# A change to a kernel

A Trainium2 kernel in raw Bass. Each change is traced through the code before it is run; then its result is given, and at the end why.

## The inputs

From the reference program:

~~~python
kernel_name = 'mk_decoder_postln_d2_seqx_r4_91c077'
~~~

The reference program's inputs, by name, type and shape:

~~~text
x: float32 [8, 256, 512]
ctx_2048: float32 [8, 256, 512]
mask_BxSxS2_ff0: float32 [8, 256, 256]
L0_attn_Wq: float32 [512, 2048]
L0_attn_Wk: float32 [512, 1024]
L0_attn_Wv: float32 [512, 1024]
L0_attn_Wg: float32 [512, 8]
L0_attn_Wc: float32 [2048, 512]
L0_attn_bc: float32 [512]
L0_ffn_w_router: float32 [512, 128]
L0_ffn_w_gate: float32 [512, 2048]
L0_ffn_w_up: float32 [512, 2048]
L0_ffn_w_down: float32 [256, 512]
L0_ffn_amplitudes: float32 [128, 8, 2]
L0_ffn_expert_scale: float32 [128]
L0_ffn_shared_w_gate: float32 [512, 512]
L0_ffn_shared_w_up: float32 [512, 512]
L0_ffn_shared_w_down: float32 [512, 512]
L1_attn_Wq: float32 [512, 512]
L1_attn_Wk: float32 [128, 512]
L1_attn_Wv: float32 [128, 512]
L1_attn_memory: float32 [128, 128]
L1_attn_memory_norm: float32 [128, 1]
L1_attn_memory_weight: float32 [1]
L1_xattn_wq: float32 [512, 512]
L1_xattn_bq: float32 [512]
L1_xattn_wk: float32 [512, 512]
L1_xattn_bk: float32 [512]
L1_xattn_wv: float32 [512, 512]
L1_xattn_bv: float32 [512]
L1_xattn_wo: float32 [512, 512]
L1_xattn_bo: float32 [512]
L1_ffn_router_w: float32 [8, 512]
L1_ffn_down_w: float32 [8, 16, 512]
L1_ffn_up_w: float32 [8, 512, 16]
~~~

## The kernel

This version passes the check below. Parts that the changes do not touch are left out, as marked.

~~~python
from contextlib import ExitStack
import numpy as np
import concourse.bass as bass
from concourse import mybir
F32 = mybir.dt.float32
F32R = mybir.dt.float32r
BF16 = mybir.dt.bfloat16
I32 = mybir.dt.int32
ALU = mybir.AluOpType
ACTF = mybir.ActivationFunctionType
AX = mybir.AxisListType
NT = 16
NP = 4
KC = 4
# ... lines 15 to 18 left out
        self.sem, self.base, self.by = sem, base, by
    def upto(self, n):
        return self.sem, self.base + n * self.by
class Steps:
    def __init__(self, e, sem):
        self.e, self.sem, self.n = e, sem, 0
# ... lines 25 to 28 left out
class Rooms:
    def __init__(self):
        self.age, self.left, self.held, self.now, self.of = list(range(-8, 0)), [()] * 8, [False] * 8, 0, {}
    def take(self, key, n=1, pack=False):
        starts = [s for s in range(0, 8, n) if not any(self.held[s:s + n])]
        b = min(starts, key=lambda s: (pack and n == 1 and not self.held[s ^ 1], max(self.age[s:s + n])))
        self.of[key] = b, tuple(dict.fromkeys(t for i in range(b, b + n) for t in self.left[i]))
        self.held[b:b + n] = [True] * n
        return b
    def give(self, key, n, *left):
        b = self.of[key][0]
        self.now += 1
        for i in range(b, b + n):
            self.held[i], self.left[i], self.age[i] = False, left, self.now
    def use(self, key, n, *left, pack=False):
        self.take(key, n, pack)
        self.give(key, n, *left)
    def __getitem__(self, key):
        return self.of[key]
class Kit:
    def __init__(self, nc, ctx, d, out):
        self.nc, self.ctx, self.d, self.out = nc, ctx, d, out
        self.sems, self.told, self.rooms = {}, {}, Rooms()
        self.PS = ctx.enter_context(nc.psum_tensor("PS", [128, 8, 512], F32))
        T = lambda name, shape, dt=F32: ctx.enter_context(nc.sbuf_tensor(name, shape, dt))
        self.xN = T("xN", [128, NT, 512])
        self.idF, self.onesF = T("idF", [128, 128]), T("onesF", [128, 128])
# ... lines 56 to 61 left out
        self.consts = self.flag("pool_consts", 1)
# ... lines 63 to 66 left out
    def flag(self, name, n, by=1):
        f = Flag(self.sem(name), self.told.get(name, 0), by)
        self.told[name] = f.base + n * by
        return f
    def dma(self, name, n=1):
        return self.flag(name, n, 16)
    def tensors(self, stack):
        return lambda name, shape, dt=F32: stack.enter_context(self.nc.sbuf_tensor(name, shape, dt))
    def steps(self, e, name):
# ... lines 76 to 78 left out
class Norm:
    def __init__(self, K, tiles, by_act, *after):
        self.K, self.tiles, self.by_act, self.after = K, list(tiles), by_act, after
# ... lines 82 to 88 left out
        K.normed = self.done.upto(n)
    def stats(self, e, step):
        K = self.K
# ... lines 92 to 95 left out
        for i, t in enumerate(self.tiles):
            for w in self.came[i]:
                e.wait_ge(*w)
            e.bn_stats(K.st[:, i, :], K.xN[:, t, :]).then_inc(step.sem, 1)
# ... lines 100 to 108 left out
        K, n = self.K, len(self.tiles)
# ... lines 110 to 112 left out
    def newton(self, e, step, rounds=2):
        K, n = self.K, len(self.tiles)
        for _ in range(rounds):
# ... lines 116 to 118 left out
            step(e.scalar_tensor_tensor(out=K.ny[:, 0:n], in0=K.nb[:, 0:n], scalar=1.5, in1=K.ny[:, 0:n],
                                        op0=ALU.add, op1=ALU.mult))
    def apply_dve(self, e):
        K = self.K
        for i, t in enumerate(self.tiles):
            e.tensor_scalar(K.xN[:, t, :], K.xN[:, t, :], K.mv[:, i, 0:1], K.ny[:, i:i + 1], ALU.subtract,
                            ALU.mult).then_inc(self.done.sem, 1)
    def hand_over(self, e):
        K, n = self.K, len(self.tiles)
        e.scalar_tensor_tensor(out=K.nc_[:, 0:n], in0=K.mv[:, 0:n, 0], scalar=-1.0, in1=K.ny[:, 0:n],
                               op0=ALU.mult, op1=ALU.mult).then_inc(self.ready.sem, 1)
    def all_dve(self, e, step):
        self.stats(e, step)
        self.seed(e, step)
        self.newton(e, step)
        if self.by_act:
            self.hand_over(e)
        else:
            self.apply_dve(e)
    def apply_act(self, e):
        K = self.K
        e.wait_ge(*self.ready.upto(1))
        for i, t in enumerate(self.tiles):
            e.activation(K.xN[:, t, :], K.xN[:, t, :], ACTF.Identity, bias=K.nc_[:, i:i + 1],
                         scale=K.ny[:, i:i + 1]).then_inc(self.done.sem, 1)
def pair3(hi, lo):
    return ((hi[0], hi[1]), (hi[0], lo[1]), (lo[0], hi[1]))
def constants(K):
    def gpsimd(e):
        step = K.steps(e, "pool_step")
        e.memset(K.onesF[:, :], 1.0)
        e.memset(K.onesel[:, :, :], 0.0)
        step(e.memset(K.idF[:, :], 0.0))
        step(e.affine_select(out=K.idF[:, :], in_=K.idF[:, :], compare_op=ALU.not_equal, fill=1.0, base=0,
                             pattern=[[-1, 128]], channel_multiplier=1))
        e.tensor_copy(K.idB[:, :], K.idF[:, :])
        for i in range(4):
            last = e.memset(K.onesel[:, i, i:i + 1], 1.0)
        last.then_inc(K.consts.sem, 1)
    nothing = lambda e: None
    return nothing, nothing, nothing, gpsimd, nothing
def attention0(K):
    nc, d, PS, xN, idF = K.nc, K.d, K.PS, K.xN, K.idF
    N = 8 * NP
    steps = [(g, p) for g in range(8) for p in range(NP)]
# ... lines 164 to 172 stand in the diff
        A = W("A", [128, 2, 3, 128])
        E = W("E", [128, 2, 384])
        sq = W("sq", [128, 2, 384])
        aT = W("aT", [128, 2, 2, 384])
# ... lines 177 to 200 stand in the diff
    s_mm, s_sq, s_at = K.flag("pe_scores", 2 * N), K.flag("act_square", 2 * N), K.flag("dve_powers", 2 * N)
    v_mm, v_act, v_dve = K.flag("pe_values", 4 * NT), K.flag("act_values", 2 * NT), K.flag("dve_values", 2 * NT)
    y_mm, y_out = K.flag("pe_attended", 2 * N), K.flag("dve_attended", 2 * N)
# ... lines 204 to 213 stand in the diff
                R.use(("qk", n, m), 1, k_out.upto(n + 1) if m == 1 else q_out.upto(2 * n + 1 + m // 2))
            for j in (0, 1):
                R.use(("gate", n, j), 1, e_exp.upto(2 * n + j + 1))
        if 2 <= n:
            for i in range(4):
                R.use(("out", n - 2, i), 1, o_add.upto(4 * (n - 2) + i + 1))
        if 1 <= n <= N:
            for j in (0, 1):
# ... lines 222 to 228 stand in the diff
            for j in (0, 1):
                R.use(("s", n, j), 2, s_sq.upto(2 * n + j + 1))
        if 1 <= n <= N:
            for h in (0, 1):
                R.use(("t", n - 1, h), 1, t_lo.upto(2 * (n - 1) + h + 1))
    rooms = dict(R.of)
    for t in range(NT):
# ... lines 236 to 261 stand in the diff
                b, left = rooms["qk", n, m]
                for w in left:
# ... lines 264 to 270 stand in the diff
                                      start=kc == 0 and i == 0, stop=kc == KC - 1 and i == 2)
                mm.then_inc(qk_mm.sem, 1)
# ... lines 273 to 286 left out
        def out(n):
            g, p = steps[n]
            for i in range(4):
# ... lines 290 to 297 left out
                for h in (0, 1):
                    for k, (y, w) in enumerate(pair3((yH, CH), (yL, CL))):
# ... lines 300 to 302 left out
        def attend(n):
            g, p = steps[n]
            for j in (0, 1):
# ... lines 306 to 308 left out
                if j == 0 and p == 0:
                    e.wait_ge(*v_act.upto(8 * (g // 2) + 8))
                    e.wait_ge(*v_dve.upto(8 * (g // 2) + 8))
                e.wait_ge(*s_at.upto(2 * n + j + 1))
                t0 = 4 * p + 2 * j
                v0, v1 = V[:, t0, g % 2, 0:129], V[:, t0 + 1, g % 2, 0:129]
                for h in (0, 1):
                    e.matmul(PS[:, b, 130 * h:130 * h + 129], aT[:, j, h, 0:128], v0, start=True, stop=True,
                             skip_group_check=True)
                for h in (0, 1):
                    e.matmul(PS[:, b + 1, 130 * h:130 * h + 129], aT[:, j, h, 128:256], v0, start=True, stop=False,
                             skip_group_check=True)
                    mm = e.matmul(PS[:, b + 1, 130 * h:130 * h + 129], aT[:, j, h, 256:384], v1, start=False,
# ... lines 322 to 337 stand in the diff
            for j in (0, 1):
                b, left = rooms["s", n, j]
# ... lines 340 to 350 left out
        def turn(n):
            for h in (0, 1):
# ... lines 353 to 355 left out
                for i in range(4):
                    j, tt = i // 2, i % 2
                    if h == 0 and tt == 0:
# ... lines 359 to 364 stand in the diff
            if 2 <= n:
                out(n - 2)
            if 1 <= n <= N:
# ... lines 368 to 396 stand in the diff
                b = rooms["qk", n, m][0]
                if m == 0 and n:
# ... lines 399 to 405 left out
                e.wait_ge(*e_mm.upto(2 * n + j + 1))
                e.activation(E[:, j, :], PS[:, b, 0:384], ACTF.Exp).then_inc(e_exp.sem, 1)
# ... lines 408 to 432 stand in the diff
                    e.activation(CH[:, :, :], gC[:, :, :], ACTF.Copy).then_inc(c_hi.sem, 1)
# ... lines 434 to 440 stand in the diff
                        e.wait_ge(*s_at.upto(2 * n + j))
                    e.wait_ge(*s_mm.upto(2 * n + j + 1))
                    e.activation(sq[:, :, :], PS[:, b:b + 2, 0:384], ACTF.Square, scale=SC).then_inc(s_sq.sem, 1)
            if 1 <= n <= N:
                for h in (0, 1):
                    b = rooms["t", n - 1, h][0]
                    if n > 1:
# ... lines 448 to 483 stand in the diff
                e.wait_ge(*(o_add.upto(4 * (n - 4) + i + 1) if n >= 4 else residual.upto(t + 1)))
                e.wait_ge(*o_mm.upto(4 * n + i + 1))
                e.tensor_tensor(xN[:, t, :], PS[:, b, :], xN[:, t, :], ALU.add).then_inc(o_add.sem, 1)
        def attended(n):
            for j in (0, 1):
# ... lines 489 to 491 left out
                e.wait_ge(*y_mm.upto(2 * n + j + 1))
                y = PS[:, b:b + 2, 0:260].rearrange("p a (h c) -> p a h c", h=2)
                step(e.tensor_scalar(nr[:, :, :, :], y[:, :, :, 128:129], 1e-6, None, ALU.add))
# ... lines 495 to 497 left out
        for n in range(N + 2):
            if n < N:
                if n:
                    e.wait_ge(*s_mm.upto(2 * n))
                e.wait_ge(*qk_mm.upto(3 * n + 2))
# ... lines 503 to 523 stand in the diff
                    e.wait_ge(*s_sq.upto(2 * n + j + 1))
                    e.wait_ge(*e_in.upto(2 * n + j + 1))
                    e.tensor_tensor(aT[:, j, :, :], sq[:, :, :], E[:, j:j + 1, :].broadcast_to([128, 2, 384]),
                                    ALU.mult).then_inc(s_at.sem, 1)
            if 1 <= n <= N:
                for h in (0, 1):
                    b = rooms["t", n - 1, h][0]
                    if n > 1:
                        e.wait_ge(*o_mm.upto(4 * (n - 1)))
# ... lines 533 to 538 stand in the diff
        e.memset(UT[:, :], 1.0)
# ... lines 540 to 543 left out
                        pattern=[[1, 128]], channel_multiplier=-1)
# ... lines 545 to 557 stand in the diff
                for j in (0, 1):
# ... lines 559 to 561 left out
                    e.tensor_scalar(A[:, j, 0, :], MSK[:, :], lg[:, c0:c0 + 1], None, ALU.mult)
                    e.tensor_scalar(A[:, j, 1, :], K.onesF[:, :], lg[:, c1:c1 + 1], None, ALU.mult)
                    e.tensor_scalar(A[:, j, 2, :], MSK[:, :], lg[:, c1:c1 + 1], None, ALU.mult).then_inc(a_in.sem, 1)
# ... lines 565 to 568 left out
                if p == NP - 1 and g + 1 < 8:
                    e.wait_ge(*in_qk.upto(g + 2))
                    e.wait_ge(*qk_hi.upto(g + 2))
                    e.tensor_tensor(QKL[:, :, :], gQK[:, :, :], QKH[:, :, :].bitcast(F32),
                                    ALU.subtract).then_inc(qk_lo.sem, 1)
            if n < NP:
# ... lines 575 to 577 left out
                for i in range(4 * n, 4 * n + 4):
                    e.tensor_tensor(xN[:, i, :], xN[:, i, :], bc[:, :], ALU.add).then_inc(residual.sem, 1)
            if 2 <= n:
                g2, p2 = steps[n - 2]
                if p2 == NP - 1 and g2 + 1 < 8:
                    e.wait_ge(*in_c.upto(g2 + 2))
                    e.wait_ge(*c_hi.upto(g2 + 2))
                    e.tensor_tensor(CL[:, :, :], gC[:, :, :], CH[:, :, :].bitcast(F32),
                                    ALU.subtract).then_inc(c_lo.sem, 1)
# ... lines 587 to 606 stand in the diff
            if n < N:
# ... lines 608 to 616 stand in the diff
                if p2 == NP - 1 and g2 + 1 < 8:
                    e.wait_ge(*c_hi.upto(g2 + 1))
                    e.wait_ge(*c_lo.upto(g2 + 1))
                    e.dma_start(gC[:, :, :], d["Wc"][g2 + 1]).then_inc(in_c.sem, 16)
            if n < N:
# ... lines 622 to 629 stand in the diff
    nc, d, PS, xN, idF = K.nc, K.d, K.PS, K.xN, K.idF
    J, U = 8, 2
    ends, came = K.ends, list(K.tx)
    SC = 32.0 ** -0.5
    with ExitStack() as ph:
        W = K.tensors(ph)
# ... lines 636 to 640 left out
        V = [W(f"cV{i}", [128, 2, 512]) for i in range(3)]
# ... lines 642 to 652 left out
    for j in range(J):
# ... lines 654 to 658 left out
        for i in range(8):
            if U == 2 or i % 2 == 0:
                put(base + i - 1, 0, "scores", j, i // (U // 2))
            put(base + i, 1, "soft", j, i)
# ... lines 663 to 674 left out
    in_c, in_v = [K.dma("dma_x%d" % y, 4) for y in (0, 1)], [K.dma("dma_ctx_v%d" % z, 3 - z // 2) for z in range(3)]
# ... lines 676 to 685 left out
    R = K.rooms = Rooms()
    R.take("scores", 4)
    norms = {}
# ... lines 689 to 708 left out
    norms[7] = Norm(K, range(12, 16), True)
    rooms = dict(R.of)
    K.rooms = Rooms()
    spans = ((0, 128), (128, 384))
    def tensor(e):
        for w in ends:
            e.wait_ge(*w)
        e.wait_ge(*K.consts.upto(1))
        for what, j, i in plan:
# ... lines 718 to 752 left out
            elif what == "pv":
# ... lines 754 to 758 left out
                e.wait_ge(*in_v[j % 3].upto(j // 3 + 1))
# ... lines 760 to 816 left out
        step = K.steps(e, "dve_step")
# ... lines 818 to 874 left out
    def gpsimd(e):
        for w in ends:
            e.wait_ge(*w)
        step = K.steps(e, "pool_step")
# ... lines 879 to 883 left out
        for what, j, i in plan:
            y = j % 2
            if what == "context":
                if j >= 2:
                    e.wait_ge(*s_in.upto(16 // U * (j - 1)))
                e.wait_ge(*in_c[y].upto(j // 2 + 1))
                e.tensor_copy(KH[y][:, :, :], cst[y][:, :, :]).then_inc(k_hi.sem, 1)
                e.wait_ge(*k_hi.upto(j + 1))
                e.tensor_tensor(KL[y][:, :, :], cst[y][:, :, :], KH[y][:, :, :].bitcast(F32),
                                ALU.subtract).then_inc(k_lo.sem, 1)
            elif what == "quotient":
# ... lines 895 to 897 left out
                e.tensor_tensor(xN[:, 2 * j + i, :], oN[:, i, :], xN[:, 2 * j + i, :], ALU.add).then_inc(added.sem, 1)
    def sync(e):
        for w in ends:
            e.wait_ge(*w)
        for j in (0, 1):
            e.dma_start(cst[j][:, :, :], d["cT"][:, :, 256 * j:256 * j + 256]).then_inc(in_c[j].sem, 16)
            e.dma_start(V[j][:, :, :], d["c"][:, 2 * j:2 * j + 2, :]).then_inc(in_v[j].sem, 16)
        for j in range(2, J):
            e.wait_ge(*k_lo.upto(j - 1))
            e.dma_start(cst[j % 2][:, :, :], d["cT"][:, :, 256 * j:256 * j + 256]).then_inc(in_c[j % 2].sem, 16)
            if j >= 3:
                e.wait_ge(*a_mm.upto(4 * j - 8))
            e.dma_start(V[j % 3][:, :, :], d["c"][:, 2 * j:2 * j + 2, :]).then_inc(in_v[j % 3].sem, 16)
    K.ends = (n_mm.upto(2 * J), a_out.upto(4 * J), n_out.upto(2 * J), added.upto(2 * J), n_rec.upto(J))
    return tensor, scalar, vector, gpsimd, sync
def experts0(K):
    nc, d, PS, xN, idF = K.nc, K.d, K.PS, K.xN, K.idF
    ends, came = K.ends, list(K.tx)
    with ExitStack() as ph:
        W = K.tensors(ph)
        XH, XL = W("bXH", [128, KC, 2048], F32R), W("bXL", [128, KC, 2048], F32R)
# ... lines 919 to 948 left out
    x_mm, x_hi, x_lo = K.flag("pe_turned", 16), K.flag("act_x_hi", 16), K.flag("dve_x_lo", 16)
# ... lines 950 to 960 left out
    R = K.rooms
# ... lines 962 to 982 left out
        K.tx[t] = (o_add.upto(t + 1),)
    rooms = dict(R.of)
    K.rooms = Rooms()
    norms = [Norm(K, range(4 * p, 4 * p + 4), True) for p in range(NP)]
    def tensor(e):
        for w in ends:
            e.wait_ge(*w)
        def tile(n):
# ... lines 991 to 997 left out
            if k == 0 and t % 4 == 0:
                e.wait_ge(*x_lo.upto(t + 4))
# ... lines 1000 to 1004 left out
        for what, p in seq:
# ... lines 1006 to 1017 left out
            elif what == "route":
# ... lines 1019 to 1023 left out
                e.wait_ge(*x_lo.upto(4 * p + 4))
# ... lines 1025 to 1096 left out
    def scalar(e):
# ... lines 1098 to 1114 left out
        for what, p in seq:
            if what == "turn":
                for kc in range(KC):
                    e.wait_ge(*x_mm.upto(4 * p + kc + 1))
                    e.activation(XH[:, kc, 512 * p:512 * p + 512], PS[:, rooms["turn", p, kc][0], :],
                                 ACTF.Copy).then_inc(x_hi.sem, 1)
# ... lines 1121 to 1163 left out
    def vector(e):
        for w in ends:
            e.wait_ge(*w)
        step = K.steps(e, "dve_step")
# ... lines 1168 to 1175 left out
        e.tensor_tensor(rL, sg[1][:, :, 0:128], rH.bitcast(F32), ALU.subtract).then_inc(r_lo.sem, 1)
# ... lines 1177 to 1187 left out
        for what, p in seq:
            if what == "turn":
                for kc in range(KC):
                    c = slice(512 * p, 512 * p + 512)
                    e.wait_ge(*x_hi.upto(4 * p + kc + 1))
                    e.tensor_tensor(XL[:, kc, c], PS[:, rooms["turn", p, kc][0], :], XH[:, kc, c].bitcast(F32),
                                    ALU.subtract).then_inc(x_lo.sem, 1)
            elif what == "choose":
# ... lines 1196 to 1201 left out
                e.tensor_tensor(pq[:, :, :], lgt, rm[:, :, :].broadcast_to([128, 4, 128]),
                                ALU.subtract).then_inc(c_in.sem, 1)
# ... lines 1204 to 1239 left out
        for t in range(NT):
# ... lines 1241 to 1244 left out
            e.tensor_tensor(tL[:, 0:2, :], PS[:, b, 0:256].rearrange("p (a c) -> p a c", a=2),
                            tH[:, 0:2, :].bitcast(F32), ALU.subtract).then_inc(u_lo.sem, 1)
            e.wait_ge(*u_hi.upto(2 * t + 2))
            e.tensor_tensor(tL[:, 2:6, :], PS[:, b + 1, :].rearrange("p (a c) -> p a c", a=4),
                            tH[:, 2:6, :].bitcast(F32), ALU.subtract).then_inc(u_lo.sem, 1)
# ... lines 1250 to 1254 left out
            e.tensor_tensor(xN[:, t, :], PS[:, rooms["out", t][0], :], xN[:, t, :], ALU.add).then_inc(o_add.sem, 1)
            if t % 4 == 3:
                norms[t // 4].all_dve(e, step)
    def gpsimd(e):
        for w in ends:
            e.wait_ge(*w)
        def split_w(k):
            e.wait_ge(*w_hi.upto(k + 1))
            e.tensor_tensor(WL[k % 2][:, :, :], sg[k % 2][:, :, :], WH[k % 2][:, :, :].bitcast(F32),
                            ALU.subtract).then_inc(w_lo.sem, 1)
# ... lines 1265 to 1267 left out
        for k in range(1, 8):
            if k <= 3:
                e.wait_ge(*d_hi.upto(k))
                e.tensor_tensor(DL[:, 2 * k - 2:2 * k, :], sg[k % 2][:, 0:2, :],
                                DH[:, 2 * k - 2:2 * k, :].bitcast(F32), ALU.subtract).then_inc(d_lo.sem, 1)
# ... lines 1273 to 1300 left out
    K.ends = (o_mm.upto(NT), u_hi.upto(2 * NT), o_add.upto(NT), t_add.upto(7 * NT), w_lo.upto(10))
    return tensor, scalar, vector, gpsimd, sync
def attention1(K):
    nc, d, PS, xN, idF = K.nc, K.d, K.PS, K.xN, K.idF
    J, B = 16, 8
    ends, came = K.ends, list(K.tx)
    with ExitStack() as ph:
        W = K.tensors(ph)
        WH, WL = W("aWH", [128, KC, 768], F32R), W("aWL", [128, KC, 768], F32R)
        PT = W("aPT", [128, 8, 2, 512])
        XH = [W(f"aXH{i}", [128, KC, 256], F32R) for i in range(2)]
        XL = [W(f"aXL{i}", [128, KC, 256], F32R) for i in range(2)]
# ... lines 1313 to 1319 left out
        V = [W(f"aV{i}", [128, 2, 8, 32]) for i in range(3)]
# ... lines 1321 to 1353 left out
    x_mm, x_hi, x_lo = K.flag("pe_turned", B), K.flag("act_x_hi", B), K.flag("dve_x_lo", B)
    k_mm, k_hi, k_lo = K.flag("pe_keys", B), K.flag("act_k_hi", B), K.flag("dve_k_lo", B)
    u_mm, v_in = K.flag("pe_project", B), K.flag("dve_values", B)
    v_mm, v_out = K.flag("pe_values", B), K.flag("act_values", B)
# ... lines 1358 to 1369 left out
    R = K.rooms
    norms = {}
# ... lines 1372 to 1402 left out
    norms[15] = Norm(K, (14, 15), True)
    rooms = dict(R.of)
    K.rooms = Rooms()
# ... lines 1406 to 1528 left out
    def scalar(e):
# ... lines 1530 to 1536 left out
        for what, j, i in plan:
# ... lines 1538 to 1551 left out
            elif what == "query":
                src = PS[:, rooms["query", j, i][0], 0:256]
# ... lines 1554 to 1594 left out
        step = K.steps(e, "dve_step")
# ... lines 1596 to 1625 left out
                e.tensor_copy(vT[:, :], PS[:, rooms["value", bt][0], 0:256]).then_inc(v_in.sem, 1)
# ... lines 1627 to 1669 left out
    def gpsimd(e):
# ... lines 1671 to 1680 left out
        for what, j, i in plan:
# ... lines 1682 to 1699 left out
            elif what in ("memory", "fin"):
                e.wait_ge(*(e_out if what == "memory" else f_out).upto(j + 1))
                for q in (0, 1):
                    t, before = 2 * bt + q, nth[what, j, q][1]
                    c = slice(256 * mp, 256 * mp + 256)
                    src = (am[:, q, :, :].rearrange("p a c -> p (a c)") if what == "memory" else
# ... lines 1706 to 1753 left out
    K.ends = (f_mm.upto(J), p_out.upto(2 * J), f_out.upto(J), added.upto(4 * J))
    return tensor, scalar, vector, gpsimd, sync
def cross1(K):
    nc, d, PS, xN, idF = K.nc, K.d, K.PS, K.xN, K.idF
    J, U = 8, 4
    ends, came = K.ends, list(K.tx)
    INV = float(np.float32(1.0 / np.sqrt(32)))
    with ExitStack() as ph:
        W = K.tensors(ph)
# ... lines 1763 to 1766 left out
        XH = [W(f"xXH{i}", [128, KC, 256], F32R) for i in range(2)]
        XL = [W(f"xXL{i}", [128, KC, 256], F32R) for i in range(2)]
        KH = [W(f"xKH{i}", [128, 4, 256], F32R) for i in range(2)]
        KL = [W(f"xKL{i}", [128, 4, 256], F32R) for i in range(2)]
        V = W("xV", [128, 2, 2, 512])
# ... lines 1772 to 1839 left out
    in_w, in_v, in_q, in_o = K.dma("dma_first"), K.dma("dma_v_weights"), K.dma("dma_xwq"), K.dma("dma_xwo")
    in_b, in_c = K.dma("dma_biases", 4), [K.dma("dma_x%d" % y, 4) for y in (0, 1)]
# ... lines 1842 to 1847 left out
    x_hi, x_lo = K.flag("act_x_hi", J), K.flag("pool_x_lo", J)
    k_mm, k_hi, k_lo = K.flag("pe_keys", 4 * J), K.flag("act_k_hi", 4 * J), K.flag("dve_k_lo", 4 * J)
    v_mm, v_out = K.flag("pe_values", 2 * J), K.flag("dve_values", 2 * J)
# ... lines 1851 to 1861 left out
    R = K.rooms
    R.take("scores", 4)
    norms = {}
# ... lines 1865 to 1917 left out
    norms[7] = Norm(K, range(12, 16), True)
    rooms = dict(R.of)
    K.rooms = Rooms()
# ... lines 1921 to 2141 left out
    def vector(e):
        for w in ends:
            e.wait_ge(*w)
        step = K.steps(e, "dve_step")
# ... lines 2146 to 2153 left out
        for what, j, i in plan:
            y = j % 2
            if what == "weight":
                src, s, _ = weight(i)
# ... lines 2158 to 2165 left out
            elif what == "weights_out" or what == "scale":
# ... lines 2167 to 2169 left out
                steps = so if what == "weights_out" else sx
# ... lines 2171 to 2330 left out
    K.ends = (o_mm.upto(2 * J), q_turned.upto(2 * J), o_turned.upto(2 * J), o_dq.upto(2 * J), o_add.upto(2 * J),
              f_out.upto(8 * J), a_out.upto(4 * J))
    return tensor, scalar, vector, gpsimd, sync
def experts1(K):
    nc, d, PS, xN, idF, out = K.nc, K.d, K.PS, K.xN, K.idF, K.out
    ends, came = K.ends, list(K.tx)
    with ExitStack() as ph:
        W = K.tensors(ph)
        XH, XL = W("fXH", [128, KC, 2048], F32R), W("fXL", [128, KC, 2048], F32R)
# ... lines 2340 to 2354 left out
    x_mm, x_hi, x_lo = K.flag("pe_turned", 16), K.flag("act_x_hi", 16), K.flag("dve_x_lo", 16)
# ... lines 2356 to 2363 left out
    R = K.rooms
# ... lines 2365 to 2379 left out
    norms = []
# ... lines 2381 to 2388 left out
    rooms = dict(R.of)
    K.rooms = Rooms()
    def tensor(e):
# ... lines 2392 to 2436 left out
        def gates(p):
# ... lines 2438 to 2470 left out
    def scalar(e):
# ... lines 2472 to 2490 left out
        def gates(p):
            e.wait_ge(*t_mm.upto(p + 1))
            e.activation(gT[:, p, :], PS[0:8, rooms["gates", p][0], :], ACTF.Copy).then_inc(t_out.sem, 1)
# ... lines 2494 to 2510 left out
        step = K.steps(e, "dve_step")
# ... lines 2512 to 2528 left out
            e.tensor_copy(lT[p % 2][:, :], PS[0:8, rooms["logits", p][0], :]).then_inc(l_out.sem, 1)
# ... lines 2530 to 2573 left out
        step = K.steps(e, "pool_step")
        step(e.memset(R8[:, :], 1.0))
        step(e.affine_select(out=R8[:, :], in_=R8[:, :], compare_op=ALU.is_ge, fill=0.0, base=0, pattern=[[1, 128]],
                             channel_multiplier=-16))
# ... lines 2578 to 2591 left out
        K = Kit(nc, ctx, d, out)
# ... lines 2593 to 2628 left out
        "Wqk": _np.stack([tiles(_np.concatenate([wq[:, 256 * g:256 * g + 256], wk[:, 128 * g:128 * g + 128]], 1))
                          for g in range(8)]),
        "Wv": _np.stack([tiles(wv[:, 256 * g:256 * g + 256]) for g in range(4)]),
        "Wc": _np.stack([tiles(wc[256 * g:256 * g + 256, :]) for g in range(8)]),
        "Wg": tiles(a["L0_attn_Wg"]), "bc": a["L0_attn_bc"],
# ... lines 2634 to 2658 left out
~~~

## The check

Each version is built for the chip and then run in the instruction-level simulator with its race detector on. The run must end, and the outputs must be finite and agree with the reference within bounds. A version can fail by a data race, a semaphore race, a deadlock, NaN or inf, wrong values, a read of memory that it has not written, or a refusal by the build. The simulator fills memory that was never written with NaN and refuses most reads of bytes that still belong to an earlier tile. The race detector takes semaphore waits and drains, with what follows from them, as order. Queue order serves between TensorE's matmuls and transposes, except in the row-tile case below; on another engine it does not order a compute instruction's write after an earlier compute instruction's read, whatever the distance. It also counts as data races, when nothing orders them, two engines on one PSUM bank and 32-partition quadrant, reads included; two matmuls from different row tiles of one tiling mode into one bank and quadrant; and two Pool instructions in which different Q7 cores both read or both write the same 16 partitions, the cores being counted from each operand's start partition. A wait on an engine's compute instruction covers its earlier compute instructions. Most reads of SBUF or PSUM bytes last written under another tensor's name are refused, padding included.

## Change 1, to the kernel above

~~~diff
--- before.py
+++ after.py
@@ -164,9 +164,9 @@
     with ExitStack() as ph:
         W = K.tensors(ph)
         XH, XL = W("aXH", [128, KC, 2048], F32R), W("aXL", [128, KC, 2048], F32R)
-        gQK, gV, gC = W("gQK", [128, KC, 384]), W("gV", [128, KC, 256]), W("gC", [128, 2, 512])
+        gQK, gV, gC = W("gQK", [128, KC, 384]), W("gV", [128, KC, 264]), W("gC", [128, 2, 512])
         QKH, QKL = W("QKH", [128, KC, 384], F32R), W("QKL", [128, KC, 384], F32R)
-        VH, VL = W("VH", [128, KC, 256], F32R), W("VL", [128, KC, 256], F32R)
+        VH, VL = W("VH", [128, KC, 264], F32R), W("VL", [128, KC, 264], F32R)
         CH, CL = W("CH", [128, 2, 512], F32R), W("CL", [128, 2, 512], F32R)
         V = W("V", [128, NT, 2, 130])
         qk = W("qk", [128, 3, 512])
@@ -177,24 +177,20 @@
         yN = W("yN", [128, 2, 2, 2, 128])
         yH, yL = W("yH", [128, 2, 512], F32R), W("yL", [128, 2, 512], F32R)
         lg, lz, l1 = W("lg", [128, NT * 8]), W("lz", [128, NT * 8]), W("l1", [128, NT * 8])
-        wg, wgH, wgL = W("wg", [128, KC, 8]), W("wgH", [128, KC, 8], F32R), W("wgL", [128, KC, 8], F32R)
         MSK, UT, DM = W("MSK", [128, 128]), W("UT", [128, 256]), W("DM", [128, 2, 128])
         bc = W("bc", [128, 512])
         nr, nr2 = W("nr", [128, 2, 2, 1]), W("nr2", [128, 2, 2, 1])
-    xst = [V[:, 8 * i:8 * i + 8, :, :].rearrange("p a b c -> p (a b c)")[:, 0:2048].rearrange("p (k n) -> p k n", k=4)
-           for i in (0, 1)]
+    xst = [xN[:, 4 * p:4 * p + 4, :] for p in range(NP)]
     SC = 128.0 ** -0.5
-    in_wg, in_x0, in_x1 = K.dma("dma_first"), K.dma("dma_x0", 2), K.dma("dma_x1", 2)
-    in_x = (in_x0, in_x1)
-    in_qk, in_v, in_c = K.dma("dma_w", 8), K.dma("dma_v_weights", 4), K.dma("dma_c_weights", 8)
+    in_x = [K.dma("dma_x%d" % p) for p in range(NP)]
+    in_qk, in_v, in_c = K.dma("dma_w", 8), K.dma("dma_v_weights", 5), K.dma("dma_c_weights", 8)
     in_bc, in_res = K.dma("dma_biases"), [K.dma("dma_quarter%d" % p) for p in range(NP)]
     x_hi, x_lo = K.flag("act_x_hi", 4), K.flag("dve_x_lo", 4)
-    g_hi, g_lo = K.flag("act_first_hi", 1), K.flag("dve_first_lo", 1)
-    qk_hi, qk_lo0, qk_lo = K.flag("act_w_hi", 8), K.flag("dve_w_lo", 1), K.flag("pool_w_lo", 7)
-    v_hi, v_lo = K.flag("act_v_hi", 4), K.flag("pool_v_lo", 4)
+    qk_hi, qk_lo = K.flag("act_w_hi", 8), K.flag("pool_w_lo", 8)
+    v_hi, v_lo0, v_lo = K.flag("act_v_hi", 4), K.flag("dve_v_lo", 1), K.flag("pool_v_lo", 3)
     c_hi, c_lo = K.flag("act_c_hi", 8), K.flag("pool_c_lo", 8)
     masks, residual = K.flag("pool_masks", 1), K.flag("pool_residual", NT)
-    lg_mm, lg_out, lg_turned = K.flag("pe_logits", 4), K.flag("dve_logits", 4), K.flag("pe_logits_turned", 4)
+    lg_act, lg_dve = K.flag("act_logits", NT // 2), K.flag("dve_logits", NT // 2)
     lz_in, soft, gates = K.flag("dve_gate_in", 1), K.flag("act_softplus", 1), K.flag("dve_gates", 2)
     qk_mm, q_out, k_out = K.flag("pe_qk", 3 * N), K.flag("act_q", 2 * N), K.flag("dve_q", N)
     a_in, e_mm, e_exp, e_in = K.flag("pool_gate_rows", 2 * N), K.flag("pe_gate", 2 * N), K.flag("act_gate", 2 * N), K.flag("pool_gate", 2 * N)
@@ -204,10 +200,8 @@
     t_mm, t_hi, t_lo = K.flag("pe_out_turned", 2 * N), K.flag("act_turned_hi", 2 * N), K.flag("dve_turned_lo", 2 * N)
     o_mm, o_add = K.flag("pe_out", 4 * N), K.flag("dve_out_added", 4 * N)
     R = K.rooms
-    R.take("lg")
-    for p in range(NP):
-        R.use(("lgm", p), 1, lg_out.upto(p + 1))
-    R.give("lg", 1, lz_in.upto(1))
+    for t in range(NT):
+        R.use(("v", 0, t), 1, (lg_dve if t % 2 else lg_act).upto(t // 2 + 1))
     for n in range(N + 2):
         if n < N:
             for m in range(3):
@@ -222,7 +216,7 @@
                 R.use(("y", n - 1, j), 2, y_out.upto(2 * (n - 1) + j + 1))
         if n < N:
             g, p = steps[n]
-            if p == 0 and g % 2 == 0:
+            if p == 0 and g % 2 == 0 and g:
                 for t in range(NT):
                     k = NT // 2 * (g // 2) + t // 2 + 1
                     R.use(("v", g, t), 1, (v_dve if t % 2 else v_act).upto(k))
@@ -236,26 +230,6 @@
         K.tx[t] = (o_add.upto(4 * (4 * 7 + t // 4) + t % 4 + 1),)
     norms = [Norm(K, range(4 * p, 4 * p + 4), True) for p in range(NP)]
     def tensor(e):
-        e.wait_ge(*g_hi.upto(1))
-        e.wait_ge(*g_lo.upto(1))
-        e.wait_ge(*K.consts.upto(1))
-        b = rooms["lg"][0]
-        for p in range(NP):
-            b1, left = rooms["lgm", p]
-            for w in left:
-                e.wait_ge(*w)
-            e.wait_ge(*x_hi.upto(p + 1))
-            e.wait_ge(*x_lo.upto(p + 1))
-            for kc in range(KC):
-                for i, (w, x) in enumerate(pair3((wgH, XH), (wgL, XL))):
-                    mm = e.matmul(PS[0:8, b1, :], w[:, kc, :], x[:, kc, 512 * p:512 * p + 512],
-                                  start=kc == 0 and i == 0, stop=kc == KC - 1 and i == 2)
-            mm.then_inc(lg_mm.sem, 1)
-            e.wait_ge(*lg_out.upto(p + 1))
-            for i in range(4):
-                src = aT[0:8, p % 2, 0, 128 * i:128 * i + 128] if i < 3 else aT[0:8, p % 2, 1, 0:128]
-                mm = e.transpose(PS[:, b, 32 * p + 8 * i:32 * p + 8 * i + 8], src, idF[0:8, 0:8])
-            mm.then_inc(lg_turned.sem, 1)
         def project(n):
             g, p = steps[n]
             for m in range(3):
@@ -264,7 +238,7 @@
                     e.wait_ge(*w)
                 if m == 0:
                     e.wait_ge(*qk_hi.upto(g + 1))
-                    e.wait_ge(*(qk_lo.upto(g) if g else qk_lo0.upto(1)))
+                    e.wait_ge(*qk_lo.upto(g + 1))
                 for kc in range(KC):
                     for i, (w, x) in enumerate(pair3((QKH, XH), (QKL, XL))):
                         mm = e.matmul(PS[:, b, :], w[:, kc, 128 * m:128 * m + 128], x[:, kc, 512 * p:512 * p + 512],
@@ -322,16 +296,20 @@
                                   stop=True, skip_group_check=True)
                 mm.then_inc(y_mm.sem, 1)
         def values(g):
+            wide = 256 if g else 264
             for t in range(NT):
                 b, left = rooms["v", g, t]
                 for w in left:
                     e.wait_ge(*w)
                 if t == 0:
                     e.wait_ge(*v_hi.upto(g // 2 + 1))
-                    e.wait_ge(*v_lo.upto(g // 2 + 1))
+                    e.wait_ge(*(v_lo.upto(g // 2) if g else v_lo0.upto(1)))
+                if g == 0 and t % 4 == 0:
+                    e.wait_ge(*x_hi.upto(t // 4 + 1))
+                    e.wait_ge(*x_lo.upto(t // 4 + 1))
                 for kc in range(KC):
                     for i, (x, w) in enumerate(pair3((XH, VH), (XL, VL))):
-                        mm = e.matmul(PS[:, b, 0:256], x[:, kc, 128 * t:128 * t + 128], w[:, kc, :],
+                        mm = e.matmul(PS[:, b, 0:wide], x[:, kc, 128 * t:128 * t + 128], w[:, kc, 0:wide],
                                       start=kc == 0 and i == 0, stop=kc == KC - 1 and i == 2)
                 mm.then_inc(v_mm.sem, 1)
         def scores(n):
@@ -359,6 +337,8 @@
                         e.wait_ge(*y_out.upto(2 * n + j + 1))
                     mm = e.transpose(PS[:, b, 128 * i:128 * i + 128], yN[:, j, tt, h, :], idF[:, :])
                 mm.then_inc(t_mm.sem, 1)
+        e.wait_ge(*K.consts.upto(1))
+        values(0)
         for n in range(N + 2):
             if n < N:
                 project(n)
@@ -368,29 +348,45 @@
                 attend(n - 1)
             if n < N:
                 g, p = steps[n]
-                if p == 0 and g % 2 == 0:
+                if p == 0 and g % 2 == 0 and g:
                     values(g)
                 scores(n)
             if 1 <= n <= N:
                 turn(n - 1)
     def scalar(e):
         step = K.steps(e, "act_step")
-        e.wait_ge(*in_wg.upto(1))
-        e.activation(wgH[:, :, :], wg[:, :, :], ACTF.Copy).then_inc(g_hi.sem, 1)
+        def value(g, t):
+            b = rooms["v", g, t][0]
+            if t == 0 and g:
+                e.wait_ge(*y_mm.upto(8 * g))
+            e.wait_ge(*v_mm.upto(NT * (g // 2) + t + 1))
+            e.activation(V[:, t, :, 0:128], PS[:, b, 0:256].rearrange("p (a c) -> p a c", a=2),
+                         ACTF.Copy).then_inc(v_act.sem, 1)
+            if g == 0:
+                e.activation(lz[:, 8 * t:8 * t + 8], PS[:, b, 256:264], ACTF.Copy).then_inc(lg_act.sem, 1)
+        e.wait_ge(*in_v.upto(2))
+        e.activation(VH[:, :, :], gV[:, :, :], ACTF.Copy).then_inc(v_hi.sem, 1)
         for p in range(NP):
-            e.wait_ge(*in_x[p % 2].upto(p // 2 + 1))
-            e.activation(XH[:, :, 512 * p:512 * p + 512], xst[p % 2], ACTF.Copy).then_inc(x_hi.sem, 1)
-            if p == 0:
-                e.wait_ge(*in_qk.upto(1))
-                e.activation(QKH[:, :, :], gQK[:, :, :], ACTF.Copy).then_inc(qk_hi.sem, 1)
+            e.wait_ge(*in_x[p].upto(1))
+            e.activation(XH[:, :, 512 * p:512 * p + 512], xst[p], ACTF.Copy).then_inc(x_hi.sem, 1)
+            if p:
+                value(0, 4 * p - 4)
+                value(0, 4 * p - 2)
+        e.wait_ge(*in_qk.upto(1))
+        e.activation(QKH[:, :, :], gQK[:, :, :], ACTF.Copy).then_inc(qk_hi.sem, 1)
+        value(0, 12)
+        value(0, 14)
         e.wait_ge(*lz_in.upto(1))
         step(e.activation(l1[:, :], lz[:, :], ACTF.Abs))
         step(e.activation(l1[:, :], l1[:, :], ACTF.Exp, scale=-1.0))
         e.activation(l1[:, :], l1[:, :], ACTF.Ln, bias=1.0).then_inc(soft.sem, 1)
-        e.wait_ge(*in_v.upto(1))
-        e.activation(VH[:, :, :], gV[:, :, :], ACTF.Copy).then_inc(v_hi.sem, 1)
         e.wait_ge(*in_c.upto(1))
         e.activation(CH[:, :, :], gC[:, :, :], ACTF.Copy).then_inc(c_hi.sem, 1)
+        def next_values(g):
+            if g + 2 < 8:
+                e.wait_ge(*in_v.upto(g // 2 + 3))
+                e.wait_ge(*v_mm.upto(NT * (g // 2) + NT))
+                e.activation(VH[:, :, 0:256], gV[:, :, 0:256], ACTF.Copy).then_inc(v_hi.sem, 1)
         def project(n):
             g, p = steps[n]
             for m in (0, 2):
@@ -408,25 +404,11 @@
             if p == NP - 1 and g + 1 < 8:
                 e.wait_ge(*in_qk.upto(g + 2))
                 e.activation(QKH[:, :, :], gQK[:, :, :], ACTF.Copy).then_inc(qk_hi.sem, 1)
-        def values(g):
-            for t in range(0, NT, 2):
-                b = rooms["v", g, t][0]
-                if t == 0 and g:
-                    e.wait_ge(*y_mm.upto(8 * g))
-                e.wait_ge(*v_mm.upto(NT * (g // 2) + t + 1))
-                e.activation(V[:, t, :, 0:128], PS[:, b, 0:256].rearrange("p (a c) -> p a c", a=2),
-                             ACTF.Copy).then_inc(v_act.sem, 1)
-            if g + 2 < 8:
-                e.wait_ge(*in_v.upto(g // 2 + 2))
-                e.wait_ge(*v_mm.upto(NT * (g // 2) + NT))
-                e.activation(VH[:, :, :], gV[:, :, :], ACTF.Copy).then_inc(v_hi.sem, 1)
         for n in range(N + 2):
             if n < N:
                 project(n)
             if 2 <= n:
                 g2, p2 = steps[n - 2]
-                if g2 == 7:
-                    norms[p2].apply_act(e)
                 if p2 == NP - 1 and g2 + 1 < 8:
                     e.wait_ge(*in_c.upto(g2 + 2))
                     e.wait_ge(*o_mm.upto(4 * (n - 2) + 4))
@@ -434,7 +416,10 @@
             if n < N:
                 g, p = steps[n]
                 if p == 0 and g % 2 == 0:
-                    values(g)
+                    if g:
+                        for t in range(0, NT, 2):
+                            value(g, t)
+                    next_values(g)
                 for j in (0, 1):
                     b = rooms["s", n, j][0]
                     if 2 * n + j:
@@ -448,36 +433,36 @@
                         e.wait_ge(*o_mm.upto(4 * (n - 1)))
                     e.wait_ge(*t_mm.upto(2 * (n - 1) + h + 1))
                     e.activation(yH[:, h, :], PS[:, b, :], ACTF.Copy).then_inc(t_hi.sem, 1)
+            if 2 <= n and steps[n - 2][0] == 7:
+                norms[steps[n - 2][1]].apply_act(e)
     def vector(e):
         step = K.steps(e, "dve_step")
-        e.wait_ge(*in_wg.upto(1))
-        e.wait_ge(*g_hi.upto(1))
-        e.tensor_tensor(wgL[:, :, :], wg[:, :, :], wgH[:, :, :].bitcast(F32), ALU.subtract).then_inc(g_lo.sem, 1)
-        for p in range(NP):
-            c = slice(512 * p, 512 * p + 512)
-            e.wait_ge(*in_x[p % 2].upto(p // 2 + 1))
-            e.wait_ge(*x_hi.upto(p + 1))
-            e.tensor_tensor(XL[:, :, c], xst[p % 2], XH[:, :, c].bitcast(F32), ALU.subtract).then_inc(x_lo.sem, 1)
-            if p == 0:
-                e.wait_ge(*in_qk.upto(1))
-                e.wait_ge(*qk_hi.upto(1))
-                e.tensor_tensor(QKL[:, :, :], gQK[:, :, :], QKH[:, :, :].bitcast(F32),
-                                ALU.subtract).then_inc(qk_lo0.sem, 1)
-        for p in range(NP):
-            b = rooms["lgm", p][0]
+        def value(g, t):
+            b = rooms["v", g, t][0]
+            if t == 1 and g:
+                e.wait_ge(*y_mm.upto(8 * g))
+            e.wait_ge(*v_mm.upto(NT * (g // 2) + t + 1))
+            e.tensor_copy(V[:, t, :, 0:128], PS[:, b, 0:256].rearrange("p (a c) -> p a c", a=2)).then_inc(v_dve.sem, 1)
+            if g == 0:
+                e.tensor_copy(lz[:, 8 * t:8 * t + 8], PS[:, b, 256:264]).then_inc(lg_dve.sem, 1)
+        e.memset(V[:, :, :, 128:129], 1.0).then_inc(gates.sem, 1)
+        e.wait_ge(*v_hi.upto(1))
+        e.tensor_tensor(VL[:, :, :], gV[:, :, :], VH[:, :, :].bitcast(F32), ALU.subtract).then_inc(v_lo0.sem, 1)
+        for p in range(NP + 1):
+            if p < NP:
+                e.wait_ge(*x_hi.upto(p + 1))
+                e.tensor_tensor(XL[:, :, 512 * p:512 * p + 512], xst[p], XH[:, :, 512 * p:512 * p + 512].bitcast(F32),
+                                ALU.subtract).then_inc(x_lo.sem, 1)
             if p:
-                e.wait_ge(*lg_turned.upto(p))
-            e.wait_ge(*lg_mm.upto(p + 1))
-            e.tensor_copy(aT[0:8, p % 2, 0, :], PS[0:8, b, 0:384])
-            e.tensor_copy(aT[0:8, p % 2, 1, 0:128], PS[0:8, b, 384:512]).then_inc(lg_out.sem, 1)
-        e.wait_ge(*lg_turned.upto(NP))
-        e.tensor_scalar(lz[:, :], PS[:, rooms["lg"][0], 0:128], 6.906768, None, ALU.add).then_inc(lz_in.sem, 1)
+                value(0, 4 * p - 3)
+                value(0, 4 * p - 1)
+        e.wait_ge(*lg_act.upto(NT // 2))
+        e.wait_ge(*lg_dve.upto(NT // 2))
+        e.tensor_scalar(lz[:, :], lz[:, :], 6.906768, None, ALU.add).then_inc(lz_in.sem, 1)
         e.wait_ge(*lz_in.upto(1))
         e.wait_ge(*soft.upto(1))
         e.scalar_tensor_tensor(out=lg[:, :], in0=lz[:, :], scalar=0.0, in1=l1[:, :], op0=ALU.min,
                                op1=ALU.subtract).then_inc(gates.sem, 1)
-        e.wait_ge(*x_lo.upto(NP))
-        e.memset(V[:, :, :, 128:129], 1.0).then_inc(gates.sem, 1)
         def out(n):
             for i in range(4):
                 b, t = rooms["out", n, i][0], 4 * steps[n][1] + i
@@ -503,21 +488,13 @@
                 e.tensor_copy(qk[:, 1, :], PS[:, rooms["qk", n, 1][0], :]).then_inc(k_out.sem, 1)
             if 2 <= n:
                 out(n - 2)
-                g2, p2 = steps[n - 2]
-                if g2 == 7:
-                    norms[p2].all_dve(e, step)
             if 1 <= n <= N:
                 attended(n - 1)
             if n < N:
                 g, p = steps[n]
-                if p == 0 and g % 2 == 0:
+                if p == 0 and g % 2 == 0 and g:
                     for t in range(1, NT, 2):
-                        b = rooms["v", g, t][0]
-                        if t == 1 and g:
-                            e.wait_ge(*y_mm.upto(8 * g))
-                        e.wait_ge(*v_mm.upto(NT * (g // 2) + t + 1))
-                        e.tensor_copy(V[:, t, :, 0:128],
-                                      PS[:, b, 0:256].rearrange("p (a c) -> p a c", a=2)).then_inc(v_dve.sem, 1)
+                        value(g, t)
                 for j in (0, 1):
                     if n:
                         e.wait_ge(*y_mm.upto(2 * n - 1 + j))
@@ -533,6 +510,8 @@
                     e.wait_ge(*t_hi.upto(2 * (n - 1) + h + 1))
                     e.tensor_tensor(yL[:, h, :], PS[:, b, :], yH[:, h, :].bitcast(F32),
                                     ALU.subtract).then_inc(t_lo.sem, 1)
+            if 2 <= n and steps[n - 2][0] == 7:
+                norms[steps[n - 2][1]].all_dve(e, step)
     def gpsimd(e):
         step = K.steps(e, "pool_step")
         e.memset(MSK[:, :], 1.0)
@@ -545,13 +524,13 @@
         e.affine_select(out=DM[:, :, :], in_=DM[:, :, :], compare_op=ALU.is_ge, fill=0.0, base=0,
                         pattern=[[0, 2], [1, 128]], channel_multiplier=-1).then_inc(masks.sem, 1)
         e.wait_ge(*masks.upto(1))
-        e.wait_ge(*in_v.upto(1))
-        e.wait_ge(*v_hi.upto(1))
-        e.tensor_tensor(VL[:, :, :], gV[:, :, :], VH[:, :, :].bitcast(F32), ALU.subtract).then_inc(v_lo.sem, 1)
+        e.wait_ge(*in_qk.upto(1))
+        e.wait_ge(*qk_hi.upto(1))
+        e.tensor_tensor(QKL[:, :, :], gQK[:, :, :], QKH[:, :, :].bitcast(F32), ALU.subtract).then_inc(qk_lo.sem, 1)
         e.wait_ge(*in_c.upto(1))
         e.wait_ge(*c_hi.upto(1))
         e.tensor_tensor(CL[:, :, :], gC[:, :, :], CH[:, :, :].bitcast(F32), ALU.subtract).then_inc(c_lo.sem, 1)
-        e.wait_ge(*gates.upto(1))
+        e.wait_ge(*gates.upto(2))
         for n in range(N + 2):
             if n < N:
                 g, p = steps[n]
@@ -587,20 +566,16 @@
             if n < N:
                 g, p = steps[n]
                 if p == 0 and g % 2 == 0 and g + 2 < 8:
-                    e.wait_ge(*in_v.upto(g // 2 + 2))
+                    e.wait_ge(*in_v.upto(g // 2 + 3))
                     e.wait_ge(*v_hi.upto(g // 2 + 2))
-                    e.tensor_tensor(VL[:, :, :], gV[:, :, :], VH[:, :, :].bitcast(F32),
+                    e.tensor_tensor(VL[:, :, 0:256], gV[:, :, 0:256], VH[:, :, 0:256].bitcast(F32),
                                     ALU.subtract).then_inc(v_lo.sem, 1)
     def sync(e):
-        e.dma_start(wg[:, :, :], d["Wg"]).then_inc(in_wg.sem, 16)
+        e.dma_start(gV[:, :, 0:256], d["Wv"][0]).then_inc(in_v.sem, 16)
+        e.dma_start(gV[:, :, 256:264], d["Wg"]).then_inc(in_v.sem, 16)
         for p in range(NP):
-            if p >= 2:
-                e.wait_ge(*x_hi.upto(p - 1))
-                e.wait_ge(*x_lo.upto(p - 1))
-            e.dma_start(xst[p % 2], d["xT"][:, :, 512 * p:512 * p + 512]).then_inc(in_x[p % 2].sem, 16)
-            if p == 0:
-                e.dma_start(gQK[:, :, :], d["Wqk"][0]).then_inc(in_qk.sem, 16)
-        e.dma_start(gV[:, :, :], d["Wv"][0]).then_inc(in_v.sem, 16)
+            e.dma_start(xst[p], d["xT"][:, :, 512 * p:512 * p + 512]).then_inc(in_x[p].sem, 16)
+        e.dma_start(gQK[:, :, :], d["Wqk"][0]).then_inc(in_qk.sem, 16)
         e.dma_start(gC[:, :, :], d["Wc"][0]).then_inc(in_c.sem, 16)
         e.dma_start(bc[:, :], d["bc"].rearrange("(a n) -> a n", a=1).broadcast_to([128, 512])).then_inc(in_bc.sem, 16)
         for n in range(N + 2):
@@ -608,9 +583,11 @@
                 g, p = steps[n]
                 if p == NP - 1 and g + 1 < 8:
                     e.wait_ge(*qk_hi.upto(g + 1))
-                    e.wait_ge(*(qk_lo.upto(g) if g else qk_lo0.upto(1)))
+                    e.wait_ge(*qk_lo.upto(g + 1))
                     e.dma_start(gQK[:, :, :], d["Wqk"][g + 1]).then_inc(in_qk.sem, 16)
             if n < NP:
+                e.wait_ge(*x_hi.upto(n + 1))
+                e.wait_ge(*x_lo.upto(n + 1))
                 e.dma_start(xN[:, 4 * n:4 * n + 4, :], d["x"][:, 4 * n:4 * n + 4, :]).then_inc(in_res[n].sem, 16)
             if 2 <= n:
                 g2, p2 = steps[n - 2]
@@ -622,8 +599,8 @@
                 g, p = steps[n]
                 if p == 0 and g % 2 == 0 and g + 2 < 8:
                     e.wait_ge(*v_hi.upto(g // 2 + 1))
-                    e.wait_ge(*v_lo.upto(g // 2 + 1))
-                    e.dma_start(gV[:, :, :], d["Wv"][g // 2 + 1]).then_inc(in_v.sem, 16)
+                    e.wait_ge(*(v_lo.upto(g // 2) if g else v_lo0.upto(1)))
+                    e.dma_start(gV[:, :, 0:256], d["Wv"][g // 2 + 1]).then_inc(in_v.sem, 16)
     K.ends = (o_mm.upto(4 * N), t_hi.upto(2 * N), o_add.upto(4 * N), e_in.upto(2 * N), c_lo.upto(8))
     return tensor, scalar, vector, gpsimd, sync
 def cross0(K):
~~~

### Trace

1. Hunks in the diff's order.
 - Buffers: `gV`, `VH`, `VL` go from 256 to 264 columns; `wg`, `wgH`, `wgL` go; `xst` becomes views of `xN` in place of `V`.
 - Flags: `in_x` is four one-DMA flags, `in_v` counts 5, `v_lo` splits into `v_lo0` (1, DVE) and `v_lo` (3, Pool), `qk_lo` is Pool's 8, `lg_act`/`lg_dve` count 8 each.
 - Rooms: `"lg"`/`"lgm"` go; `("v", 0, t)` is taken 16 times first and skipped in the loop for g=0.
 - PE: the logits block goes; `values(0)`, 264 wide, runs before the loop.
 - ACT and DVE: new prologues with `value(g, t)`; `next_values`; the norms move to the end of an iteration.
 - Pool: the first QKL replaces the first VL; `gates.upto(2)`.
 - Sync: two DMAs into `gV`, four into `xN`; the residual reload waits on `x_hi` and `x_lo`.

2. Space. Each widened tensor gains 4*8*4 = 128 bytes a partition, 384 in all; the three removed tensors held 4*8*4 = 128 each, 384 in all. The net is zero.

3. First `gV` load. Two DMAs share `in_v`. Could a partial count satisfy the wait? ACT waits `in_v.upto(2)`, which is 32, and only two DMAs are then in flight, so 32 needs all of both. The Trainium skill's DMA page warns that DMAs in flight sharing a semaphore can fill each other's count. The third DMA is issued only after `e.wait_ge(*v_hi.upto(g // 2 + 1))`, and ACT's `v_hi` 1 follows the 32, so nothing else can contribute. DVE reads `gV` after `v_hi.upto(1)` and inherits that order.

4. Staging in `xN`. Chunk p is `xN[:, 4p:4p+4, :]`, [128, 4, 512], matching `XH[:, :, 512p:512p+512]`. The residual DMA overwrites the same bytes for n=0..3. Is it after both readers? `e.wait_ge(*x_hi.upto(n + 1))` and the `x_lo` line cover the ACT read and the DVE read; the earlier DMA is covered through ACT's `in_x[p].upto(1)`. The tensor name is the same, and Pool's residual add reads the reload.

5. PSUM in `values(0)`. Ages start at -8..-1, so t=0..7 take banks 0..7 and t=8..15 take them again. An output is 264*4 = 1056 bytes, within one 2048-byte bank. Each bank has one reading engine, by parity of t. `value(0, t)` reads columns 0:256 and then 256:264; the flag left for the room is on the second read, so t=8 waits `lg_act.upto(1)`, after both reads of bank 0. ACT's order is 0,2 / 4,6 / 8,10 / 12,14 and DVE's 1,3 / 5,7 / 9,11 / 13,15, so `t//2+1` is exact. The last trip, t=15, leaves `lg_dve.upto(8)`. Later rooms inherit these flags, and PE's call order (values(0), project, ...) matches the room order.

6. Can the prologue deadlock? PE at t=0 needs VH, VL, XH0, XL0 and the constants. ACT issues VH, XH0, XH1, then value 0,2. DVE issues memset, VL, XL0, XL1, then 1,3. At t=4 PE needs `x_lo` 2, which precedes DVE's value 1. At t=8 it needs `x_lo` 3: DVE issues XL2 after value 3, and XH2 follows ACT's value 2; those values need only t=0..3. At t=12, XL3 follows value 7 and XH3 follows value 6. ACT then does QKH, 12, 14, waits `lz_in`, which needs `lg_act` 8 and `lg_dve` 8, all issued earlier. Pool's waits on `qk_hi` 1, `c_hi` 1 and `gates` 2 come after the constants, which is all PE needs from Pool by then. No cycle appears.

7. Logits. `lz[:, 8*t:8*t+8]` receives tokens on partitions for tile t. The old transposes wrote column 32p+8i = 8(4p+i), the same place. All 128 columns are written, even blocks by ACT and odd by DVE, on disjoint bytes. The in-place add waits both flags at 8. ACT's Abs waits `lz_in`; DVE waits `soft` before writing `lg`. The constant 6.906768 is unchanged.

8. `gates` order is reversed: the memset of V's ones column is now the first increment, `lg` the second. Pool reads `lg` after `gates.upto(2)`, so the swap is matched. PE reads column 128 after `v_dve.upto(8)`, and those copies follow the memset on DVE. The removed `x_lo.upto(NP)` before the memset protected the staging in V, which no longer exists.

9. Later VH/VL rounds. At g=0 ACT waits `in_v.upto(3)` and `v_mm.upto(16)`, then writes `VH[:, :, 0:256]`. DVE's earlier read of VH is ordered: PE waited `v_lo0` before those matmuls. Pool writes VL after `v_hi.upto(2)`, hence after `v_mm` 16. PE at g=2 waits `v_hi` 2 and `v_lo` 1. At g=4, Pool and ACT wait `in_v` 5 and sync waits `v_lo` 2; PE at g=6 waits `v_hi` 4 and `v_lo` 3. Totals 5, 4 and 3 agree with the flags. For g>0 only 256 columns are read, and 256:264 were written by DVE and ACT for g=0.

10. First QKL on Pool. `qk_lo` 1 is this one; the loop adds g+2, up to 8. PE waits g+1 and sync waits g+1 before reloading `gQK`, so ACT's next QKH cannot overtake Pool's read of the old one. Constants: Pool reads `onesF` after `gates` 2, which descends from matmuls behind PE's `K.consts.upto(1)`.

11. `V` and `v_act`. ACT and DVE copies write columns 0:128, disjoint from the memset; 8 increments for g=0 and 8 each for 2, 4, 6 give 32, and `attend` still waits 8*(g//2)+8. `y_mm.upto(8*g)` stays for g>0.

12. Norm move. At n=30..33 DVE runs `all_dve` last and ACT runs `apply_act` last. ACT's end of n waits `ready` from DVE's end of n, whose own t_lo needs ACT's earlier `t_hi` and PE's `o_mm`. The flags match in order. Does the phase's end lose cover? `t_hi.upto(64)` at n=32 no longer covers norm 2's apply, but norm 3's apply at n=33 already fell outside it. Norm's own waits lie in left-out lines; its call order is unchanged.

13. Semaphore names: `dma_x0` and `dma_x1` end at 16 and cross0's flags take their base from `told`; no removed flag name remains in the printed attention0 lines.

14. Weighing. No printed place yields a fault. The riskiest new access is the residual DMA over the transposed staging in `xN`, closed by `e.wait_ge(*x_lo.upto(n + 1))` with its `x_hi` partner. The forecast is a pass, with slight doubt left for the unprinted lines.

Verdict before the run: it passes the check (chance of passing: 88 in 100).

### Result

The version passed the check. It also gave the right result on a Trainium2 chip.

## Why change 1 passed

A near version failed with a data race:

~~~text
PsumBankConflict: PSUM bank conflict (core 0): Activation READ(PS) and the earlier DVE READ(PS) both use PSUM bank 0, partitions 0-31, and nothing orders them: the earlier instruction is DVE instruction #5 and engine Activation is only synchronized with DVE instructions through #3.
Prior Instruction I-20020 : DVE TensorScalarPtr wait:S[pe_values]>=1 out=[dt.float32@lz_set:[[128, 128], [1, 8]]] in=[dt.float32@PS_set+256:[[4096, 128], [1, 8]], 6.906768] op0=AluOpType.add reverse0=False op1=AluOpType.bypass reverse1=False apply_transpose=False is_tensor_scalar_addr=False is_scalar_tensor_tensor=False is_tensor_tensor_scan=False negate_second_output=False  update:S[dve_gate_in]++1
[cut]
~~~

From that version to this one (the hunks that bear on the fault; one other is left out):

~~~diff
--- before.py
+++ after.py
@@ -191,5 +191,6 @@
     c_hi, c_lo = K.flag("act_c_hi", 8), K.flag("pool_c_lo", 8)
     masks, residual = K.flag("pool_masks", 1), K.flag("pool_residual", NT)
-    lz_in, soft, gates = K.flag("dve_gate_in", NT), K.flag("act_softplus", 1), K.flag("dve_gates", 2)
+    lg_act, lg_dve = K.flag("act_logits", NT // 2), K.flag("dve_logits", NT // 2)
+    lz_in, soft, gates = K.flag("dve_gate_in", 1), K.flag("act_softplus", 1), K.flag("dve_gates", 2)
     qk_mm, q_out, k_out = K.flag("pe_qk", 3 * N), K.flag("act_q", 2 * N), K.flag("dve_q", N)
     a_in, e_mm, e_exp, e_in = K.flag("pool_gate_rows", 2 * N), K.flag("pe_gate", 2 * N), K.flag("act_gate", 2 * N), K.flag("pool_gate", 2 * N)
@@ -201,5 +202,5 @@
     R = K.rooms
     for t in range(NT):
-        R.use(("v", 0, t), 1, (v_dve if t % 2 else v_act).upto(t // 2 + 1), lz_in.upto(t + 1))
+        R.use(("v", 0, t), 1, (lg_dve if t % 2 else lg_act).upto(t // 2 + 1))
     for n in range(N + 2):
         if n < N:
@@ -362,4 +363,6 @@
             e.activation(V[:, t, :, 0:128], PS[:, b, 0:256].rearrange("p (a c) -> p a c", a=2),
                          ACTF.Copy).then_inc(v_act.sem, 1)
+            if g == 0:
+                e.activation(lz[:, 8 * t:8 * t + 8], PS[:, b, 256:264], ACTF.Copy).then_inc(lg_act.sem, 1)
         e.wait_ge(*in_v.upto(2))
         e.activation(VH[:, :, :], gV[:, :, :], ACTF.Copy).then_inc(v_hi.sem, 1)
@@ -441,8 +444,6 @@
             e.wait_ge(*v_mm.upto(NT * (g // 2) + t + 1))
             e.tensor_copy(V[:, t, :, 0:128], PS[:, b, 0:256].rearrange("p (a c) -> p a c", a=2)).then_inc(v_dve.sem, 1)
-        def logits(t):
-            e.wait_ge(*v_mm.upto(t + 1))
-            e.tensor_scalar(lz[:, 8 * t:8 * t + 8], PS[:, rooms["v", 0, t][0], 256:264], 6.906768, None,
-                            ALU.add).then_inc(lz_in.sem, 1)
+            if g == 0:
+                e.tensor_copy(lz[:, 8 * t:8 * t + 8], PS[:, b, 256:264]).then_inc(lg_dve.sem, 1)
         e.memset(V[:, :, :, 128:129], 1.0).then_inc(gates.sem, 1)
         e.wait_ge(*v_hi.upto(1))
@@ -454,9 +455,10 @@
                                 ALU.subtract).then_inc(x_lo.sem, 1)
             if p:
-                for t in range(4 * p - 4, 4 * p):
-                    if t % 2:
-                        value(0, t)
-                    logits(t)
-        e.wait_ge(*lz_in.upto(NT))
+                value(0, 4 * p - 3)
+                value(0, 4 * p - 1)
+        e.wait_ge(*lg_act.upto(NT // 2))
+        e.wait_ge(*lg_dve.upto(NT // 2))
+        e.tensor_scalar(lz[:, :], lz[:, :], 6.906768, None, ALU.add).then_inc(lz_in.sem, 1)
+        e.wait_ge(*lz_in.upto(1))
         e.wait_ge(*soft.upto(1))
         e.scalar_tensor_tensor(out=lg[:, :], in0=lz[:, :], scalar=0.0, in1=l1[:, :], op0=ALU.min,
~~~

The easiest place to break is who reads the `("v", 0, t)` banks. The logits now share a bank with the values: columns 0:256 go to `V`, 256:264 to `lz`.

In the near version DVE's `logits(t)` read 256:264 for every t, while ACT's `value(0, t)` read 0:256 for even t. The prior in the message, `wait:S[pe_values]>=1` with `in=[dt.float32@PS_set+256`, is `logits(0)`: DVE instruction #5 after memset, VL, XL0 and XL1. The Activation reader is likely `value(0, 0)`, which waits for the same matmul. ACT knew DVE only through #3, XL0's `x_lo`, passed on by PE. The near room left two flags, but those hold back PE's next write, not one reader against the other.

Here the engine that copies the values also reads the logits: `e.activation(lz[:, 8 * t:8 * t + 8], PS[:, b, 256:264], ACTF.Copy)` on ACT for even t, `e.tensor_copy` on DVE for odd t. Sixteen tiles over eight banks keep the parity, so each bank has one reader. The room leaves the later read's flag, `(lg_dve if t % 2 else lg_act).upto(t // 2 + 1)`. The constant 6.906768 is added in SBUF after both flags reach 8.

The rule, two engines on one bank and quadrant with reads included, comes from the message and the check; the Trainium skill's PSUM page agrees and reports wrong data from colliding reads.

The trace in hindsight. The forecast was right. Step 5 decided it: "Each bank has one reading engine, by parity of t", together with the flag sitting on the second read. Step 7 closed the in-place add by both flags at 8. Step 14 called the residual DMA the riskiest access; the near run puts the real danger in step 5's banks, which the trace had already closed. Step 12 rested on left-out Norm lines and on later phases' waits; the simulator pass settles that no race was reported there, and the chip run that the values came out right. It also settles step 6's start-up order. How the near version behaves on a chip was not run.

To carry over. When a change widens a matmul so that one PSUM bank holds two results, check that one engine reads both, or that a wait orders the two readers. Disjoint columns of one bank and quadrant still collide.
